# A change to a kernel

A Trainium2 kernel in raw Bass. Each change is traced through the code before it is run; then its result is given, and at the end why.

## The inputs

The reference program's inputs, by name, type and shape:

~~~text
x: float32 [12500, 16]
src: int32 [400000]
dst: int32 [400000]
edge_attr_8: float32 [400000, 8]
node_vec1: float32 [12500, 1]
L0_gnn_W1: float32 [16, 96]
L0_gnn_a_src1: float32 [3, 32]
L0_gnn_a_dst1: float32 [3, 32]
L0_gnn_b1: float32 [96]
L0_gnn_W2: float32 [96, 32]
L0_gnn_a_src2: float32 [1, 32]
L0_gnn_a_dst2: float32 [1, 32]
L0_gnn_b2: float32 [32]
L0_gnn_Wf: float32 [32, 16]
L0_gnn_bf: float32 [16]
L1_gnn_W1: float32 [16, 32]
L1_gnn_b1: float32 [32]
L1_gnn_gamma: float32 [32]
L1_gnn_beta: float32 [32]
L1_gnn_W2: float32 [32, 16]
L1_gnn_b2: float32 [16]
L2_gnn_W1: float32 [64, 32]
L2_gnn_b1: float32 [64]
L2_gnn_W2: float32 [16, 64]
L2_gnn_b2: float32 [16]
L3_gnn_W_msg_tp: float32 [16, 8, 16]
L3_gnn_W_msg_lin: float32 [16, 16]
L3_gnn_W_upd_tp: float32 [16, 16, 16]
L3_gnn_W_upd_lin: float32 [16, 16]
~~~

## The kernel

This version passes the check below. Parts that the changes do not touch are left out, as marked.

~~~python
import numpy as np
import concourse.bass as bass
from concourse import mybir
from contextlib import ExitStack
F32 = mybir.dt.float32
BF16 = mybir.dt.bfloat16
F16 = mybir.dt.float16
I32 = mybir.dt.int32
ALU = mybir.AluOpType
ACT = mybir.ActivationFunctionType
AX = mybir.AxisListType
P = 128
N, E = 12500, 400000
LANE = E // P
CH = 125
NCH = LANE // CH
PAIRS = NCH // 2
GRP = 5
NG = CH // GRP
DG = 4
DC = DG * GRP
SG = NG - DG
SC = SG * GRP
# ... lines 24 to 33 left out
PCH = CH - PC
# ... lines 35 to 42 left out
class Chain:
    def __init__(self, eng, sem):
        self.eng, self.sem, self.n, self.base, self.starts = eng, sem, 0, [], []
# ... lines 46 to 56 left out
    def leave(self, count, per):
        assert self.n - self.starts[-1] == per, (self.n - self.starts[-1], per)
        self.n = self.starts.pop() + count * per
# ... lines 60 to 75 left out
class Ctx:
    def __init__(self, nc, stack):
        self.nc, self.stack, self.count = nc, stack, 0
# ... lines 79 to 82 left out
    def sem(self, name):
        sem = self.stack.enter_context(self.nc.semaphore(name))
        self.stack.callback(self.nc.sync.sem_clear, sem)
        return sem
    def pool_dma_sem(self, name):
        sem = self.stack.enter_context(self.nc.semaphore(name))
# ... lines 89 to 95 left out
def node_linear(k, name, src, w, out, K, M):
    groups = NT // GRP
    with ExitStack() as st:
        c = Ctx(k.nc, st)
        stage = [c.sb(f"{name}_stage{b}", [P, GRP, K]) for b in range(2)]
# ... lines 101 to 103 left out
        staged, transposed, copied, product, evacuated = (
            c.sem(name + s) for s in ("_staged", "_transposed", "_copied", "_product", "_evacuated"))
        with k.nc.Block() as block:
            @block.vector
            def _(v):
                def stage_group(n, b, first=False):
                    if not first:
                        v.wait_ge(transposed, n - 1)
                    v.tensor_copy(stage[b][:, :, :], src[:, cols(n, GRP), :]).then_inc(staged, 1)
# ... lines 113 to 134 left out
            def _(pe):
                def transpose(n, b):
                    pe.wait_ge(staged, n + 1)
                    pe.nop(nofuse=True)
                    for g in range(GRP):
                        mm = pe.transpose(pT[b][:, g * P:(g + 1) * P], stage[b][:, g, :], k.ident[:, :])
                    mm.then_inc(transposed, 1)
                def multiply(n, b, first=False):
                    pe.wait_ge(copied, n + 1)
                    if not first:
# ... lines 145 to 207 left out
def store_nodes(k, name, parts, table):
    with ExitStack() as st:
        c = Ctx(k.nc, st)
        stored = c.sem(name + "_stored")
        with k.nc.Block() as block:
            @block.sync
            def _(s):
                at = 0
                view = table[0:NP, :].rearrange("(t p) f -> p t f", p=P)
# ... lines 217 to 228 left out
def lane_carries(k, name, last, F, order, op, scans):
    with ExitStack() as st:
# ... lines 231 to 237 left out
        got, sent = c.pool_dma_sem(name + "_got"), c.pool_dma_sem(name + "_sent")
        buf, table = k.lanes[0:P, 0:F], k.carried[0:P + 1, 0:F]
        scanned = 2 if op == ALU.add else 3
        with k.nc.Block() as block:
            @block.vector
            def _(v):
# ... lines 244 to 252 left out
                v.wait_ge(got, 16)
                ch(v.tensor_tensor(ends[:, :], ends[:, :], carried[:, :], op))
            @block.gpsimd
            def _(g):
                g.indirect_dma_start(out=ends[:, :], out_offset=None, in_=scans[0:E, :],
                                     in_offset=bass.IndirectOffsetOnAxis(ap=order["mend_from"][:, 0:1], axis=0)
                                     ).then_inc(got, 16)
# ... lines 260 to 265 left out
            def _(s):
                with k.nc.allow_non_contiguous_dma("transpose of a small tile"):
# ... lines 268 to 272 left out
                    s.dma_start(table[0:P, :].rearrange("p f -> f p"), T[:, :]).then_inc(shifted, 16)
                    s.wait_ge(shifted, 16)
                    s.dma_start(carried[1:P, :], table[0:P - 1, :]).then_inc(back, 16)
def mend_tables(k, name, order, first_id):
    tab = k.dram(name + "_tab", [NP, 3])
    with ExitStack() as st:
# ... lines 279 to 281 left out
        to = c.sb(name + "_to", [P, 1])
# ... lines 283 to 289 left out
        got, step = c.pool_dma_sem(name + "_got"), c.sem(name + "_step")
        with k.nc.Block() as block:
            @block.gpsimd
            def _(g):
                g.indirect_dma_start(out=row[:, :], out_offset=None, in_=tab,
                                     in_offset=bass.IndirectOffsetOnAxis(ap=first_id[:, 0:1], axis=0)
                                     ).then_inc(got, 16)
            @block.vector
            def _(v):
                ch = Chain(v, step)
                v.wait_ge(got, 16)
# ... lines 301 to 308 left out
def extract(k, name, scans, order, out, F, op):
    with ExitStack() as st:
# ... lines 311 to 313 left out
        staged, joined = ([c.sem(f"{name}_{s}{b}") for b in range(2)] for s in ("staged", "joined"))
        got = [c.pool_dma_sem(f"{name}_got{b}") for b in range(2)]
        shape = [P, XT, F]
        with k.nc.Block() as block:
            @block.gpsimd
            def _(g):
                def step(i, b, j):
                    g.wait_ge(joined[b], j + 1)
                    g.tensor_copy(si[b][:, :], order["end"][:, cols(i, XT)]).then_inc(staged[b], 1)
                    g.wait_ge(staged[b], j + 1)
                    g.nop(nofuse=True)
                    for t in range(XT):
                        g.indirect_dma_start(out=gs[b][:, t, :], out_offset=None, in_=scans[0:E, :],
                                             in_offset=bass.IndirectOffsetOnAxis(ap=si[b][:, t:t + 1], axis=0)
                                             ).then_inc(got[b], 16)
                with g.Fori(0, NT // XT // 2) as j:
                    step(2 * j, 0, j)
                    step(2 * j + 1, 1, j)
            @block.vector
            def _(v):
                for b in range(2):
                    v.sem_inc(joined[b], 1)
                def step(i, b, j):
                    v.wait_ge(got[b], (j + 1) * (16 * XT))
                    if op == ALU.add:
                        v.tensor_tensor(out[:, cols(i, XT), :], gs[b][:, :, :],
                                        bc(order["some"][:, cols(i, XT)], shape, 2), ALU.mult).then_inc(joined[b], 1)
                    else:
                        v.tensor_tensor(out[:, cols(i, XT), :], gs[b][:, :, :],
                                        bc(order["none_neg"][:, cols(i, XT)], shape, 2), ALU.add).then_inc(joined[b], 1)
                with v.Fori(0, NT // XT // 2) as j:
                    step(2 * j, 0, j)
                    step(2 * j + 1, 1, j)
def spread(k, name, values, F, table, first):
    view = table_view(k, F, E + NP)
    with ExitStack() as st:
        c = Ctx(k.nc, st)
        si = c.sb(name + "_si", [P, XT], I32)
        sv = c.sb(name + "_sv", [P, XT, F])
        staged = c.sem(name + "_staged")
        sent, got = c.pool_dma_sem(name + "_sent"), c.pool_dma_sem(name + "_got")
        with k.nc.Block() as block:
            @block.gpsimd
            def _(g):
                with g.Fori(0, NT // XT) as i:
                    g.tensor_copy(si[:, :], k.by_dst["begin"][:, cols(i, XT)]).then_inc(staged, 1)
                    g.tensor_copy(sv[:, :, :], values[:, cols(i, XT), :]).then_inc(staged, 1)
                    g.wait_ge(staged, 2 * i + 2)
                    g.nop(nofuse=True)
                    for t in range(XT):
                        g.indirect_dma_start(out=view, in_=sv[:, t, :], in_offset=None,
                                             out_offset=bass.IndirectOffsetOnAxis(ap=si[:, t:t + 1], axis=0)
                                             ).then_inc(sent, 16)
                    g.wait_ge(sent, (i + 1) * (16 * XT))
                    g.nop(nofuse=True)
                g.indirect_dma_start(out=first, out_offset=None, in_=table,
                                     in_offset=bass.IndirectOffsetOnAxis(ap=k.first_dst[:, 0:1], axis=0)
                                     ).then_inc(got, 16)
# ... lines 372 to 383 stand in the diff
def setup(k, x, src, dst):
    c = k
    with ExitStack() as st:
        t = Ctx(k.nc, st)
        iota_i = t.sb("iota_i", [P, P], I32)
        part_i = t.sb("part_i", [P, 1], I32)
        part_one = t.sb("part_one", [P, P])
        lane_first = t.sb("lane_first", [P, 1], I32)
        loaded, made, step, whole_out = (t.sem(s) for s in ("su_loaded", "su_made", "su_step", "su_whole"))
        xclear = t.sem("su_xclear")
        with k.nc.Block() as block:
            @block.sync
            def _(s):
                s.dma_start(c.dst_i[:, :], dst.rearrange("(p c) -> p c", p=P)).then_inc(loaded, 16)
                s.dma_start(c.src_i[:, :], src.rearrange("(p c) -> p c", p=P)).then_inc(loaded, 16)
                s.wait_ge(xclear, 2)
                with k.nc.allow_non_contiguous_dma("one value of each lane"):
                    s.dma_start(lane_first[1:P, :],
                                dst.rearrange("(p c) -> p c", p=P)[0:P - 1, LANE - 1:LANE]).then_inc(loaded, 16)
                    s.dma_start(c.first_dst[:, :],
                                dst.rearrange("(p c) -> p c", p=P)[:, 0:1]).then_inc(loaded, 16)
                s.dma_start(c.x[:, 0:FULL, :],
                            x[0:FULL * P, :].rearrange("(t p) f -> p t f", p=P)).then_inc(loaded, 16)
                s.dma_start(c.x[0:REST, FULL, :], x[FULL * P:N, :]).then_inc(loaded, 16)
                s.wait_ge(made, 1)
                s.dma_start(c.by_dst["whole_row"].rearrange("a p -> p a"), c.whole[:, :]).then_inc(whole_out, 16)
                s.wait_ge(whole_out, 16)
            @block.gpsimd
            def _(g):
                g.iota(iota_i[:, :], pattern=[[1, P]], base=0, channel_multiplier=0).then_inc(step, 1)
                g.iota(part_i[:, :], pattern=[[0, 1]], base=0, channel_multiplier=1).then_inc(step, 1)
            @block.vector
            def _(v):
                v.memset(lane_first[:, :], -1).then_inc(xclear, 1)
                v.memset(c.x[:, FULL:NT, :], 0.0).then_inc(xclear, 1)
                v.wait_ge(step, 2)
                ch = Chain(v, step)
                ch.n = 2
                ch(v.tensor_copy(c.iota[:, :], iota_i[:, :]))
                ch(v.tensor_copy(c.part[:, :], part_i[:, :]))
                ch(v.tensor_scalar(c.ident[:, :], c.iota[:, :], c.part[:, 0:1], None, ALU.is_equal))
                ch(v.tensor_scalar(c.before[:, :], c.iota[:, :], c.part[:, 0:1], None, ALU.is_gt))
                ch(v.memset(c.ones[:, :], 1.0))
                ch(v.tensor_copy(c.ident_b[:, :], c.ident[:, :]))
                ch(v.tensor_scalar(c.ident128_b[:, :], c.ident[:, :], float(P), None, ALU.mult))
                ch(v.memset(c.earlier[:, 0:(GRP - 1) * P], 1.0))
                ch(v.tensor_scalar(c.earlier[:, (GRP - 1) * P:], c.iota[:, :], c.part[:, 0:1], None, ALU.is_lt))
                ch(v.memset(c.node_mask[:, :], 1.0))
# ... lines 432 to 438 left out
SPREAD_F = 17
# ... lines 440 to 442 left out
def digits(k, name, src_i, lo, hi):
    with ExitStack() as st:
        t = Ctx(k.nc, st).sb(name + "_t", [P, LANE], I32)
        def body(v, ch):
            ch(v.tensor_scalar(t[:, :], src_i[:, :], P - 1, None, ALU.bitwise_and))
            ch(v.tensor_copy(lo[:, :], t[:, :]))
            ch(v.tensor_scalar(t[:, :], src_i[:, :], 7, None, ALU.logical_shift_right))
# ... lines 450 to 490 left out
                    ch(v.tensor_tensor(ge[:, :, :], bc(pos[:, :], [P, NT, P], 2), bc(lane0[:, :], [P, NT, P], 1),
                                       ALU.is_ge))
                    ch(v.tensor_reduce(lane[:, :], ge[:, :, :], axis=AX.X, op=ALU.add))
                ch(v.tensor_copy(order["end_lane"][:, :], le[:, :]))
                ch(v.tensor_tensor(order["cross"][:, :], le[:, :], ls[:, :], ALU.is_gt))
                ch(v.tensor_tensor(order["cross"][:, :], order["cross"][:, :], order["some"][:, :], ALU.mult))
                v.wait_ge(iotad, 1)
                ch(v.tensor_copy(idf[:, :], idx[:, :]))
                ch(v.tensor_tensor(endf[:, :], start[:, :], idf[:, :], ALU.subtract))
                ch(v.tensor_tensor(endf[:, :], endf[:, :], order["some"][:, :], ALU.mult))
                ch(v.tensor_tensor(endf[:, :], endf[:, :], idf[:, :], ALU.add))
                ch(v.tensor_copy(order["begin"][:, :], endf[:, :]))
def new_order(k, name):
    o = {}
    for f in ("start", "some", "none_neg", "cross", "count"):
        o[f] = k.sb(f"{name}_{f}", [P, NT])
    for f in ("end", "end_lane", "begin"):
        o[f] = k.sb(f"{name}_{f}", [P, NT], I32)
    for f in ("mend_from", "mend_to"):
        o[f] = k.sb(f"{name}_{f}", [P, 1], I32)
    o["whole_row"] = k.dram(f"{name}_whole_row", [1, P])
    return o
def scan_chunk(v, ch, data, keep, carry, F, op=ALU.mult, op1=ALU.add, at=0):
    for f in range(F):
        ch.loose(v.tensor_tensor_scan(data[:, :, at + f], keep, data[:, :, at + f], carry[:, f:f + 1], op, op1))
    ch.wait()
    ch(v.tensor_copy(carry[:, 0:F], data[:, CH - 1, at:at + F]))
def histogram_steps():
    size = 4 * GRP
    steps = [(at, min(size, DC - at), True) for at in range(0, DC, size)] + [(at, min(size, CH - at), False) for at in range(DC, CH, size)]
    return steps, max(n for _, n, _ in steps)
def histograms(k, c, name):
    digits_of = ((k.dst_lo, k.dst_hi), (k.src_lo, k.src_hi))
    counts = (k.by_dst["count"], k.by_src["count"], k.src_direct)
    steps, most = histogram_steps()
    made = [sum(4 * -(-n // GRP) for _, n, _ in steps[0:q + 1]) for q in range(len(steps))]
    oh_lo = [[c.sb(f"{name}_oh_lo{o}{b}", [P, most, P], BF16) for b in range(2)] for o in range(2)]
    oh_hi = [[c.sb(f"{name}_oh_hi{o}{b}", [P, most, NT], BF16) for b in range(2)] for o in range(2)]
    acc = [c.ps(f"{name}_acc{o}", [P, 512]) for o in range(3)]
    cleared, ready, used, counted, zero_made, zeroed = (
        c.sem(name + s) for s in ("_cleared", "_ready", "_used", "_counted", "_zero_made", "_zeroed"))
    zeros = c.sb(name + "_zeros", [P, SPREAD_PIECE])
    def scalar(a):
        a.wait_ge(zero_made, 1)
        flat = k.spread_buf[:].rearrange("(r p f) -> r p f", p=P, f=SPREAD_PIECE)
        for r in range(SPREAD_PIECES):
            a.dma_start(flat[r], zeros[:, :]).then_inc(zeroed, 16)
        a.wait_ge(zeroed, 16 * SPREAD_PIECES)
    def vector_first(v):
# ... lines 540 to 552 stand in the diff
                v.tensor_tensor(oh_hi[o][b][:, part, :], bc(hi[:, at], [P, m, NT], 2),
                                bc(k.iota[:, 0:NT], [P, m, NT], 1), ALU.is_equal).then_inc(ready, 1)
    def vector_last(v):
        v.wait_ge(used, NCH * len(steps) + 2)
        for o in range(3):
            v.tensor_copy(counts[o][:, :], acc[o][:, 0:NT]).then_inc(counted, 1)
    def tensor_first(pe):
        pe.wait_ge(cleared, 1)
        for o in range(3):
            mm = pe.matmul(acc[o][:, 0:NT], oh_lo[0][0][:, 0, :], oh_lo[0][0][:, 1, 0:NT], start=True, stop=True,
                           skip_group_check=True)
        mm.then_inc(used, 2)
    def tensor(pe, i, q, b):
        start, n, direct = steps[q]
        pe.wait_ge(ready, i * made[-1] + made[q])
        for o in range(2):
            for g in range(n):
                mm = pe.matmul(acc[2 if o and direct else o][:, 0:NT], oh_lo[o][b][:, g, :], oh_hi[o][b][:, g, :],
                               start=False, stop=True, skip_group_check=True)
        mm.then_inc(used, 1)
    return LongSteps(vector, tensor, len(steps), 0, vector_first=vector_first, vector_last=vector_last,
                     tensor_first=tensor_first, scalar=scalar)
class LongSteps:
    def __init__(self, vector, tensor, steps, chained, vector_first=None, vector_last=None, tensor_first=None,
                 scalar=None):
        none = lambda eng: None
# ... lines 579 to 587 stand in the diff
class Side:
    def __init__(self, vector, tensor, steps, ranges, vector_first=None, vector_last=None, tensor_first=None,
                 scalar=None, tensor_rows=None):
        none = lambda eng: None
        self.vector, self.tensor, self.steps, self.ranges = vector, tensor, steps, ranges
        self.groups = sum(end - start for start, end, _ in ranges)
        self.vector_first, self.vector_last = vector_first or none, vector_last or none
        self.tensor_first, self.scalar, self.tensor_rows = tensor_first or none, scalar or none, tensor_rows
def gat_gather(k, name, table, F, heads, edges, maxes, carry, side):
    FX = F - heads
    with ExitStack() as st:
        c = Ctx(k.nc, st)
        G = [c.sb(f"{name}_G{b}", [P, CH, F]) for b in range(2)]
        S = [c.sb(f"{name}_S{b}", [P, CH, heads]) for b in range(2)]
        stage = [c.sb(f"{name}_stage{b}", [P, CH], I32) for b in range(2)]
        neg = c.sb(name + "_neg", [P, CH])
        side = side(k, c, name + "h")
        staged = [c.sem(f"{name}_staged{b}") for b in range(2)]
# ... lines 606 to 623 stand in the diff
                    for h in range(heads):
                        ch.loose(v.tensor_tensor_scan(S[b][:, :, h], neg[:, :], G[b][:, :, FX + h],
                                                      carry[:, h:h + 1], ALU.add, ALU.max))
                    ch.wait()
                    v.tensor_copy(carry[:, 0:heads], S[b][:, CH - 1, :]).then_inc(scanned, 1)
                    v.wait_ge(scanned, i + 1)
                over_chunks(v, chunk, ch, 1 + heads + side.chained)
                side.vector_last(v)
            @block.tensor
            def _(pe):
                side.tensor_first(pe)
                over_chunks(pe, lambda i, b, j: side.tensor_chunk(pe, i, b))
            @block.scalar
            def _(a):
                side.scalar(a)
            @block.sync
            def _(s):
                for b in range(2):
                    s.sem_inc(stored[b], 32)
                def chunk(i, b, j):
                    s.wait_ge(scanned, i + 1)
                    s.dma_start(edges.rearrange("p (c f) -> p c f", f=F)[:, cols(i), :],
                                G[b][:, :, :]).then_inc(stored[b], 16)
                    s.dma_start(rows(maxes)[:, cols(i), :], S[b][:, :, :]).then_inc(stored[b], 16)
                over_chunks(s, chunk)
                s.wait_ge(stored[0], 32 * (PAIRS + 2))
                s.wait_ge(stored[1], 32 * (PAIRS + 1))
def gat_weigh(k, name, F, heads, edges, scans, first, carry):
    FX = F - heads
    FO = heads * FX + heads
    with ExitStack() as st:
        c = Ctx(k.nc, st)
        G = [c.sb(f"{name}_G{b}", [P, CH, F]) for b in range(2)]
        X = [c.sb(f"{name}_X{b}", [P, CH, 2 * heads]) for b in range(2)]
        W = [c.sb(f"{name}_W{b}", [P, CH, FO]) for b in range(2)]
        begin = c.sb(name + "_begin", [P, CH])
        e1 = c.sb(name + "_e1", [P, CH, heads])
        loaded = [c.sem(f"{name}_loaded{b}") for b in range(2)]
        stored = [c.sem(f"{name}_stored{b}") for b in range(2)]
        scanned, step, logits, probs = (c.sem(name + s) for s in ("_scanned", "_step", "_logits", "_probs"))
        with k.nc.Block() as block:
            @block.sync
            def _(s):
                for b in range(2):
                    s.sem_inc(stored[b], 16)
                def load(i, b):
                    s.dma_start(G[b][:, :, :],
                                edges.rearrange("p (c f) -> p c f", f=F)[:, cols(i), :]).then_inc(loaded[b], 16)
# ... lines 672 to 689 left out
            def _(v):
                ch = Chain(v, step)
                ch(v.memset(carry[:, 0:FO], 0.0))
                def chunk(i, b, j):
# ... lines 694 to 698 left out
                    scan_chunk(v, ch, X[b], keep, first, 2 * heads)
                    ch(v.tensor_tensor(e1[:, :, :], G[b][:, :, FX:F], X[b][:, :, 0:heads], ALU.add))
# ... lines 701 to 706 left out
                    for h in range(heads):
                        ch.loose(v.tensor_tensor(W[b][:, :, h * FX:(h + 1) * FX], G[b][:, :, 0:FX],
# ... lines 709 to 723 left out
def gcn_gather(k, name, table, values, left, scans, carry, side):
    with ExitStack() as st:
        c = Ctx(k.nc, st)
        G = [c.sb(f"{name}_G{b}", [P, CH, D]) for b in range(2)]
        stage = [c.sb(f"{name}_stage{b}", [P, PCH], I32) for b in range(2)]
        staged = [c.sem(f"{name}_staged{b}") for b in range(2)]
        got = [c.pool_dma_sem(f"{name}_got{b}") for b in range(2)]
        stored = [c.sem(f"{name}_stored{b}") for b in range(2)]
        scanned, step = c.sem(name + "_scanned"), c.sem(name + "_step")
        side = side(k, c, name + "h")
        match = Match(k, c, name + "m", left)
        with k.nc.Block() as block:
            @block.gpsimd
            def _(g):
                over_chunks(g, lambda i, b, j: gather_column_loop(
                    g, k, i, j, b, table, G, stage, staged, stored, 16, got, k.src_i, PCH))
            @block.vector
            def _(v):
# ... lines 742 to 744 left out
                side.vector_first(v)
                def chunk(i, b, j):
                    match.heat(v, i, 0)
                    v.wait_ge(stored[b], (j + 1) * 16)
                    for m in range(max(NB + 1, side.groups)):
# ... lines 750 to 753 left out
                        if m < side.groups:
                            side.vector(v, ch, i, side.ranges[0][0] + m)
                        if 1 <= m <= NB:
                            match.empty(v, G[b], i, m - 1)
                    v.wait_ge(match.emptied, (i + 1) * NB + 2)
                    v.wait_ge(got[b], (j + 1) * (16 * PCH))
                    for f in range(D):
                        ch.loose(v.tensor_tensor_scan(G[b][:, :, f], k.keep_d[:, cols(i)], G[b][:, :, f],
                                                      carry[:, f:f + 1], ALU.mult, ALU.add))
                    ch.wait()
                    v.tensor_copy(carry[:, 0:D], G[b][:, CH - 1, :]).then_inc(scanned, 1)
                    v.wait_ge(scanned, i + 1)
                over_chunks(v, chunk, ch, D + side.groups * side.steps)
                side.vector_last(v)
            @block.tensor
            def _(pe):
                match.tensor_first(pe)
                side.tensor_first(pe)
                def chunk(i, b, j):
                    for m in range(max(NB + 1, side.groups)):
                        if m < side.groups:
                            side.tensor_rows(pe, i, side.ranges[0][0] + m)
                        if m < NB:
                            match.multiply(pe, i, m)
                        if 1 <= m <= NB:
                            match.collapse(pe, i, m - 1)
                        if m < side.groups:
                            side.tensor(pe, i, side.ranges[0][0] + m, False)
                over_chunks(pe, chunk)
            @block.scalar
            def _(a):
                side.scalar(a)
            @block.sync
            def _(s):
                for b in range(2):
                    s.sem_inc(stored[b], 16)
                def chunk(i, b, more=True):
                    if more:
                        for m in range(NB):
                            match.reload(s, i, m)
                    s.wait_ge(scanned, i + 1)
                    s.dma_start(rows(scans)[:, cols(i), :], G[b][:, :, :]).then_inc(stored[b], 16)
                for m in range(NB):
                    match.load(s, 0, m)
                with s.Fori(0, PAIRS) as j:
                    chunk(2 * j, 0)
                    chunk(2 * j + 1, 1)
                chunk(NCH - 1, 0, False)
                s.wait_ge(stored[0], 16 * (PAIRS + 2))
                s.wait_ge(stored[1], 16 * (PAIRS + 1))
def count_in_group(k, c, name):
    per = 3
    steps = -(-SG // per)
    pB = [c.ps(f"{name}_pB{b}", [P, 2048]) for b in range(2)]
    junk = [c.sb(f"{name}_junk{g}", [P, (g + 1) * P]) for g in range(GRP)]
    src_f = c.sb(name + "_src_f", [P, per * GRP])
# ... lines 810 to 820 stand in the diff
                                             scalar=src_f[:, e:e + 1], in1=k.earlier[:, (GRP - 1 - g) * P:],
                                             op0=ALU.is_equal, op1=ALU.mult, accum_out=k.cnt5[:, g:g + 1])
                ch.loose(ins)
            ch.wait()
            ch(v.tensor_copy(k.rank[:, bass.ds(i * CH + DC + group * GRP, GRP)], k.cnt5[:, :]))
        v.sem_inc(used, 1)
    def tensor(pe, i, q, b):
        pe.wait_ge(used, i * steps + q + 1)
        for e in range(len(groups(q)) * GRP):
            at = bass.ds(i * CH + DC + q * per * GRP + e, 1)
            pe.matmul(pB[b][:, e * P:(e + 1) * P], k.src_lo[:, at].to_broadcast([P, P]), k.ident_b[:, :],
                      start=True, stop=False)
            mm = pe.matmul(pB[b][:, e * P:(e + 1) * P], k.src_hi[:, at].to_broadcast([P, P]), k.ident128_b[:, :],
                           start=False, stop=True)
        mm.then_inc(rowed, 1)
    return LongSteps(vector, tensor, steps, steps + SG * (GRP + 1), tensor_first=lambda pe: pe.sem_inc(used, 2))
def count_before_group(k, c, name, q0, groups, table_in):
    pB = c.ps(name + "_pB", [P, 1024])
    pT = c.ps(name + "_pT", [P, 512])
    pR = c.ps(name + "_pR", [P, 512])
    table = k.free_place
    oh_lo = c.sb(name + "_oh_lo", [P, GRP, P], BF16)
    oh_hi = c.sb(name + "_oh_hi", [P, GRP, NT], BF16)
    loT = c.sb(name + "_loT", [P, GRP, P])
    prod = c.sb(name + "_prod", [P, GRP, NT])
    r5 = c.sb(name + "_r5", [P, GRP])
    rowed, hot, hotT, looked, added, copied, ranked = (
        c.sem(name + s) for s in ("_rowed", "_hot", "_hotT", "_looked", "_added", "_copied", "_ranked"))
    def vector(v, ch, i, q):
        n = i * groups + (q - q0)
        at = bass.ds(i * CH + q * GRP, GRP)
        v.wait_ge(added, n + 1)
        v.tensor_tensor(oh_lo[:, :, :], bc(k.src_lo[:, at], [P, GRP, P], 2), bc(k.iota[:, :], [P, GRP, P], 1),
                        ALU.is_equal).then_inc(hot, 1)
        ch(v.tensor_tensor(oh_hi[:, :, :], bc(k.src_hi[:, at], [P, GRP, NT], 2),
                           bc(k.iota[:, 0:NT], [P, GRP, NT], 1), ALU.is_equal))
        v.wait_ge(rowed, n + 1)
        v.tensor_scalar(loT[:, :, :], pB[:, 0:GRP * P].rearrange("p (g q) -> p g q", g=GRP), k.part[:, 0:1], None,
                        ALU.is_equal).then_inc(hotT, 1)
        v.wait_ge(looked, n + 1)
        ch(v.tensor_tensor(prod[:, :, :], pR[:, 0:GRP * NT].rearrange("p (g t) -> p g t", g=GRP), oh_hi[:, :, :],
                           ALU.mult))
        ch(v.tensor_reduce(r5[:, :], prod[:, :, :], axis=AX.X, op=ALU.add))
        v.tensor_tensor(k.rank[:, at], r5[:, :], k.rank[:, at], ALU.add).then_inc(ranked, 1)
        v.wait_ge(ranked, n + 1)
    def tensor_first(pe):
        pe.matmul(pT[:, 0:NT], k.ident[:, :], table_in[:, :], start=True, stop=True,
                  skip_group_check=True).then_inc(added, 1)
    def tensor_rows(pe, i, q):
        for g in range(GRP):
# ... lines 871 to 874 left out
    def tensor(pe, i, q, direct):
# ... lines 876 to 878 left out
        for g in range(GRP):
            mm = pe.matmul(pR[:, g * NT:(g + 1) * NT], loT[:, g, :], table[:, :], start=True, stop=True)
# ... lines 881 to 885 left out
    def scalar(a):
        with a.Fori(0, NCH * groups + 1) as n:
            a.wait_ge(added, n + 1)
            a.activation(table[:, :], pT[:, 0:NT], ACT.Copy).then_inc(copied, 1)
    return Side(vector, tensor, 3, [(q0, q0 + groups, False)], tensor_first=tensor_first, scalar=scalar,
                tensor_rows=tensor_rows)
def scatter_column_loop(g, k, i, j, b, view, M, stage, staged, ready, sent, parts=1):
    g.tensor_copy(stage[b][:, :], k.rank[:, bass.ds(i * CH + DC, SC)]).then_inc(staged[b], 1)
    g.wait_ge(staged[b], j + 1)
    for t in range(SC):
        if parts == 1 and t == 0 or parts > 1 and t % GRP == 0:
            g.wait_ge(ready, i + 1 if parts == 1 else i * NG + (DG + t // GRP + 1))
            g.nop(nofuse=True)
        g.indirect_dma_start(out=view, in_=M[b][:, DC + t, :], in_offset=None,
                             out_offset=bass.IndirectOffsetOnAxis(ap=stage[b][:, t:t + 1], axis=0)
                             ).then_inc(sent[b], 16)
def match_rows(k, name):
    with ExitStack() as st:
# ... lines 904 to 909 left out
        staged, transposed, step, stored = (c.sem(name + s) for s in ("_staged", "_transposed", "_step", "_stored"))
        with k.nc.Block() as block:
            @block.tensor
            def _(pe):
                pe.wait_ge(staged, 1)
# ... lines 915 to 918 left out
            def _(v):
                ch = Chain(v, step)
                v.tensor_copy(src_f[:, :, :], k.src_i[:, :].rearrange("p (i c) -> p i c", c=CH)[:, :, PCH:CH]
                              ).then_inc(staged, 1)
# ... lines 923 to 936 left out
class Match:
    def __init__(self, k, c, name, left):
# ... lines 939 to 944 left out
        self.first = c.sb(name + "_first", [P, MJ])
# ... lines 946 to 953 left out
    def vector_first(self, v, ch, values):
        k = self.k
        ch(v.tensor_scalar(self.first[:, :], k.iota[:, 0:MJ], float(P), k.part[:, 0:1], ALU.mult, ALU.add))
# ... lines 957 to 968 left out
        v.sem_inc(self.masked, 2)
        v.sem_inc(self.emptied, 2)
    def tensor_first(self, pe):
        pe.sem_inc(self.multiplied, 2)
        pe.sem_inc(self.folded, 2)
# ... lines 974 to 982 left out
    def heat(self, v, i, m):
        v.wait_ge(self.rows_in[m], i * 32 + 32)
        v.wait_ge(self.multiplied, i * NB + m + 1)
        for j in range(MJ):
            v.tensor_scalar(self.hot[m % 2][:, j, :], self.row[:, 0, m * BE * P:(m + 1) * BE * P],
                            self.first[:, j:j + 1], None, ALU.is_equal).then_inc(self.heated, 1)
# ... lines 989 to 1015 left out
    def empty(self, v, G, i, m):
# ... lines 1017 to 1019 left out
        v.tensor_copy(G[:, PCH + m * BE:PCH + (m + 1) * BE, :],
# ... lines 1021 to 1046 left out
    def vector(self, v, k, M, i, d, b):
        m = i * DC + d
        at = bass.ds(i * CH + d, 1)
        v.wait_ge(self.added, m + 1)
        v.tensor_tensor(self.oh_lo[b][:, :], k.iota[:, :], k.src_lo[:, at].to_broadcast([P, P]),
                        ALU.is_equal).then_inc(self.made, 1)
        v.tensor_tensor(self.oh_hi[b][:, :], k.iota[:, 0:NT], k.src_hi[:, at].to_broadcast([P, NT]),
                        ALU.is_equal).then_inc(self.hot, 1)
        v.wait_ge(self.hot, m + 5)
        v.tensor_tensor(self.wide[b][:, :, :], bc(self.oh_hi[b][:, :], [P, NT, D], 2),
                        M[:, bass.ds(d, 1), 0:D].to_broadcast([P, NT, D]), ALU.mult).then_inc(self.made, 1)
# ... lines 1058 to 1068 left out
def sheaf_edges(k, name, table, scans, messages, first, carry, w1, b1, w2, b2, direct, wide):
    F = D + 1
    with ExitStack() as st:
        c = Ctx(k.nc, st)
        G = [c.sb(f"{name}_G{b}", [P, CH, F]) for b in range(2)]
# ... lines 1074 to 1076 left out
        stage = [c.sb(f"{name}_stage{b}", [P, CH], I32) for b in range(2)]
# ... lines 1078 to 1091 left out
        staged = [c.sem(f"{name}_staged{b}") for b in range(2)]
        rstaged = [c.sem(f"{name}_rstaged{b}") for b in range(2)]
        got = [c.pool_dma_sem(f"{name}_got{b}") for b in range(2)]
# ... lines 1095 to 1098 left out
        stored = c.sem(name + "_stored")
# ... lines 1100 to 1103 left out
        with k.nc.Block() as block:
            @block.gpsimd
            def _(g):
                def gather(i, b, j):
                    gather_column_loop(g, k, i, j, b, table, G, stage, staged, free, 1, got, k.src_i)
                def scatter(i, b, j):
                    scatter_column_loop(g, k, i, j, b, messages, M, rstage, rstaged, messaged, sent)
                for b in range(2):
                    g.sem_inc(mfree[b], 1)
# ... lines 1113 to 1123 left out
            def _(v):
                for b in range(2):
                    v.sem_inc(free[b], 1)
# ... lines 1127 to 1138 left out
                def chunk(i, b, j, direct_before):
# ... lines 1140 to 1143 left out
                    scan_chunk(v, ch, X[b], keep, first, F)
                    v.wait_ge(got[b], (j + 1) * (16 * CH))
                    def pair_group(q):
                        at = bass.ds(q * GRP, GRP)
                        ch(v.tensor_copy(pair[:, :, 0, :], G[b][:, at, 0:D]))
                        v.tensor_copy(pair[:, :, 1, :], X[b][:, at, 0:D]).then_inc(paired, 1)
                    def evacuate(q):
                        v.wait_ge(vectored, i * NG + q + 1)
# ... lines 1152 to 1154 left out
                    def group_dots(q):
                        at = bass.ds(q * GRP, GRP)
                        ch.loose(v.tensor_tensor(sq[:, :, 0:2, :], V[:, at, :, :], V[:, at, :, :], ALU.mult))
                        ch.loose(v.tensor_tensor(sq[:, :, 2, :], V[:, at, 0, :], G[b][:, at, 0:D], ALU.mult))
# ... lines 1159 to 1163 left out
                    def group_step(q, half=None):
                        v.wait_ge(transposed, i * NG + q + 1)
                        pair_group(q + 1)
                        v.wait_ge(evacuated, i * NG + q)
# ... lines 1168 to 1172 left out
                    v.wait_ge(transposed, i * NG + 1)
# ... lines 1174 to 1182 left out
                    with v.Fori(DC, NG - 1) as q:
                        ch.enter(q - DC, 5)
                        group_step(q)
                        ch.leave(NG - 1 - DC, 5)
                    v.wait_ge(evacuated, i * NG + (NG - 1))
                    group_dots(NG - 2)
                    evacuate(NG - 1)
                    v.wait_ge(evacuated, (i + 1) * NG)
                    group_dots(NG - 1)
# ... lines 1192 to 1203 left out
                    v.tensor_copy(M[b][:, :, D], k.src_i[:, cols(i)]).then_inc(messaged, 1)
                    v.wait_ge(stored, (i + 1) * 16)
                    take_off(A, G[b][:, :, 0:D], 0, dots[:, :, 2])
                    reflect(A, A, 1)
                    v.tensor_tensor(O[:, :, :], A, bc(G[b][:, :, D], [P, CH, D], 2),
# ... lines 1209 to 1216 left out
                per = 2 + F + 1 + 5 * NG + 4 + 2 * (2 + 5) + 1 + D
# ... lines 1218 to 1229 left out
            def _(pe):
                def chunk(i, direct_before):
# ... lines 1232 to 1250 left out
                    def group_step(q, d=None, half=0):
                        hidden_layer(i * NG + q)
                        transpose(i * NG + q + 1)
                        if d is not None:
                            sums.tensor(pe, i - 1, d, half)
                        pe.wait_ge(copied, i * NG + q + 2)
                        vectors(i * NG + q)
                    transpose(i * NG)
# ... lines 1259 to 1262 left out
                    with pe.Fori(DC + 1, NG - 1) as q:
                        group_step(q)
                    hidden_layer(i * NG + (NG - 1))
                    pe.wait_ge(evacuated, i * NG + (NG - 1))
                    vectors(i * NG + (NG - 1))
# ... lines 1268 to 1276 left out
            def _(a):
# ... lines 1278 to 1284 left out
                def chunk(i, b, j):
                    copy(i * NG)
                    with a.Fori(0, NG - 1) as q:
                        relu(i * NG + q)
                        copy(i * NG + q + 1)
                    relu(i * NG + (NG - 1))
                over_chunks(a, chunk)
            @block.sync
            def _(s):
                s.sem_inc(stored, 16)
# ... lines 1295 to 1310 left out
def src_order_scan(k, name, messages, scans, carry, F, find_keep):
    with ExitStack() as st:
        c = Ctx(k.nc, st)
        G = [c.sb(f"{name}_G{b}", [P, SC, F]) for b in range(2)]
# ... lines 1315 to 1317 left out
        stored = [c.sem(f"{name}_stored{b}") for b in range(2)]
# ... lines 1319 to 1321 left out
        with k.nc.Block() as block:
            @block.sync
            def _(s):
                for b in range(2):
                    s.sem_inc(stored[b], 16)
# ... lines 1327 to 1330 left out
                def load(i, b):
                    s.dma_start(G[b][:, :, :], rows(messages, LS)[:, cols(i, SC), :]).then_inc(loaded[b], 16)
# ... lines 1333 to 1352 left out
            def _(v):
# ... lines 1354 to 1358 left out
                def chunk(i, b, j):
                    v.wait_ge(loaded[b], (j + 1) * 16)
                    if find_keep:
                        ids = G[b][:, :, D]
# ... lines 1363 to 1367 left out
                    for f in range(D):
                        ch.loose(v.tensor_tensor_scan(O[b][:, :, f], k.keep_s[:, cols(i, SC)], G[b][:, :, f],
# ... lines 1370 to 1376 left out
def product_edges(k, name, attr, messages, first, w, direct, wide):
    with ExitStack() as st:
# ... lines 1379 to 1397 left out
        with k.nc.Block() as block:
            @block.gpsimd
            def _(g):
                for b in range(2):
                    g.sem_inc(mfree[b], 1)
                def scatter(i, b, j):
                    scatter_column_loop(g, k, i, j, b, messages, M, rstage, rstaged, silued, sent, NG)
# ... lines 1405 to 1412 left out
            def _(v):
                ch = Chain(v, step)
                ch(v.memset(begin[:, :], 0.0))
                def chunk(i, b, j):
# ... lines 1417 to 1420 left out
                    scan_chunk(v, ch, X[b], keep, first, D)
                    def outer_products(q):
                        at = bass.ds(q * GRP, GRP)
                        v.wait_ge(transposed, i * NG + q + 1)
# ... lines 1425 to 1429 left out
                    v.wait_ge(silued, i * NG + DG)
# ... lines 1431 to 1437 left out
                    v.wait_ge(outered, (i + 1) * NG)
                    v.sem_inc(dfree, 1)
                    v.sem_inc(used, 1)
                v.sem_inc(dfree, 2)
# ... lines 1442 to 1445 left out
            def _(pe):
                pe.sem_inc(transposed, 1)
# ... lines 1448 to 1459 left out
                def chunk(i, b, j):
                    with pe.Fori(0, DG + 1) as q:
                        transpose(i * NG + q)
                        multiply(i * NG + q)
                    with pe.Fori(0, DC // 2) as m:
                        for half in range(2):
                            n = i * NG + 2 * m + (DG + 1 + half)
# ... lines 1467 to 1472 left out
            def _(a):
                def chunk(i, b, j):
# ... lines 1475 to 1477 left out
                    with a.Fori(0, NG) as q:
                        n = i * NG + q
# ... lines 1480 to 1500 left out
def program(nc, x, src, dst, attr, w, out):
    with ExitStack() as st:
        k = Ctx(nc, st)
        k.src_i = k.sb("src_i", [P, LANE], I32)
# ... lines 1505 to 1508 left out
        k.before = k.sb("before", [P, P])
# ... lines 1510 to 1520 left out
        first = k.sb("first", [P, SPREAD_F])
# ... lines 1522 to 1535 left out
        with ExitStack() as s12:
            c = Ctx(nc, s12)
            with ExitStack() as s0:
                k.dst_i = Ctx(nc, s0).sb("dst_i", [P, LANE], I32)
                setup(k, x, src, dst)
                digits(k, "ds", k.src_i, k.src_lo, k.src_hi)
            match_rows(k, "mr")
            with ExitStack() as s2:
                k.h2 = Ctx(nc, s2).sb("h2", [P, NT, C2 + 2])
                gat1(k, w, dst, carry, first, y)
                gat2(k, w, carry, first, y)
            gcn(k, w, carry, y, scan16, tab16, tab16b)
        k.keep_s = k.sb("keep_s", [P, LS])
        sheaf(k, w, carry, first, y, scan16, messages)
        product(k, w, carry, first, y, scan16, messages2, attr)
        stored = k.sem("out_stored")
# ... lines 1552 to 1570 left out
def gat1(k, w, dst, carry, first, y):
    nc = k.nc
    F = D + H1
# ... lines 1574 to 1577 left out
    with ExitStack() as st:
# ... lines 1579 to 1618 left out
        for name, order, lane_edges in (("g1o", k.by_dst, LANE), ("g1q", k.by_src, LS)):
            order_tables(k, name, order["count"], order, lane_edges)
        mend_tables(k, "g1m", k.by_dst, k.first_dst)
        gat_between(k, "g1", H1, al, sv, pself, maxes, stab, carry, first)
        gat_weigh(k, "g1w", F, H1, edges, scans, first, carry)
# ... lines 1624 to 1637 left out
def gat_between(k, name, heads, al, sv, pself, maxes, stab, carry, first):
# ... lines 1639 to 1661 left out
    spread(k, name + "p", sv, 2 * heads, stab, first[:, 0:2 * heads])
# ... lines 1663 to 1676 left out
def gat2(k, w, carry, first, y):
    nc = k.nc
    F = C2 + 1
# ... lines 1680 to 1682 left out
    with ExitStack() as st:
# ... lines 1684 to 1693 left out
        gat_between(k, "g2", 1, k.h2[:, :, C2:C2 + 2], sv, pself, maxes, stab, carry, first)
        gat_weigh(k, "g2w", F, 1, edges, scans, first, carry)
# ... lines 1696 to 1726 left out
def gcn(k, w, carry, y, scan16, tab16, tab16b):
    nc = k.nc
    HG = 32
    with ExitStack() as st:
# ... lines 1731 to 1741 left out
        vector_block(k, "cd", lambda v, ch: ch(v.tensor_scalar(
            dinv[:, :], k.by_dst["count"][:, :], 1.0, None, ALU.add)))
        root_inverse(k, "cr", dinv[:, :], dinv[:, :], 1.0)
        def aggregate(name, values, table, side):
            vector_block(k, name + "a", lambda v, ch: ch(v.tensor_tensor(
                xs[:, :, :], values, bc(dinv[:, :], [P, NT, D], 2), ALU.mult)))
            store_nodes(k, name + "b", [xs[:, :, :]], table)
            gcn_gather(k, name + "c", table, xs[:, :, :], agg, scan16, carry, side)
# ... lines 1750 to 1755 left out
        half = SG // 2 + 1
# ... lines 1757 to 1763 left out
        aggregate("c2", y[:, :, :], tab16b, lambda k, c, n: count_before_group(
            k, c, n, DG + half, SG - half, k.free_place))
# ... lines 1766 to 1813 left out
def sheaf(k, w, carry, first, y, scan16, messages):
    nc = k.nc
    tab = k.dram("tab5", [NP, D + 1])
    with ExitStack() as st:
# ... lines 1818 to 1836 left out
        def degrees(v, ch):
            ch(v.tensor_copy(xd[:, :, 0:D], k.x[:, :, :]))
            ch(v.tensor_tensor(xd[:, :, D], k.by_dst["count"][:, :], k.by_src["count"][:, :], ALU.add))
# ... lines 1840 to 1843 left out
        spread(k, "sp", xd, D + 1, tab, first[:, 0:D + 1])
        sheaf_edges(k, "se", tab, scan16, messages, first, carry,
# ... lines 1846 to 1866 left out
def product(k, w, carry, first, y, scan16, messages, attr):
# ... lines 1868 to 1871 left out
    with ExitStack() as st:
# ... lines 1873 to 1885 left out
        spread(k, "pp", k.x, D, tab, first[:, 0:D])
        product_edges(k, "pe", attr, messages, first, wm, direct, (y, agg))
# ... lines 1888 to 1943 left out
~~~

## The check

Each version is built for the chip and then run in the instruction-level simulator with its race detector on. The run must end, and the outputs must be finite and agree with the reference within bounds. A version can fail by a data race, a semaphore race, a deadlock, NaN or inf, wrong values, a read of memory that it has not written, or a refusal by the build. The simulator fills memory that was never written with NaN and refuses most reads of bytes that still belong to an earlier tile.

## Change 1, to the kernel above

~~~diff
--- before.py
+++ after.py
@@ -372,12 +372,14 @@
                 g.wait_ge(got, 16)
 def table_view(k, F, n):
     return k.spread_buf[0:n * F].rearrange("(r f) -> r f", f=F)
-def gather_column_loop(g, k, i, j, b, table, G, stage, staged, freed, credit, got, index, count=CH):
+def gather_column_loop(g, k, i, j, b, table, G, stage, staged, freed, credit, got, index, count=CH, begun=None):
     g.wait_ge(freed[b], (j + 1) * credit)
     g.tensor_copy(stage[b][:, 0:count], index[:, bass.ds(i * CH, count)]).then_inc(staged[b], 1)
     g.wait_ge(staged[b], j + 1)
     g.nop(nofuse=True)
     for t in range(count):
+        if begun and t % GRP == 0:
+            g.sem_inc(begun, 1)
         g.indirect_dma_start(out=G[b][:, t, :], out_offset=None, in_=table,
                              in_offset=bass.IndirectOffsetOnAxis(ap=stage[b][:, t:t + 1], axis=0)
                              ).then_inc(got[b], 16)
@@ -540,13 +542,14 @@
         v.memset(zeros[:, :], 0.0).then_inc(zero_made, 1)
         v.memset(oh_lo[0][0][:, 0:2, :], 0.0).then_inc(cleared, 1)
         v.wait_ge(cleared, 1)
-    def vector(v, ch, i, q, b):
+    def vector(v, ch, i, q, b, landed):
         start, n, _ = steps[q]
         v.wait_ge(used, i * len(steps) + q + 1)
         for first in range(0, n, GRP):
             m = min(GRP, n - first)
             part = slice(first, first + m)
             at = bass.ds(i * CH + start + first, m)
+            landed(start + first + 1)
             for o, (lo, hi) in enumerate(digits_of):
                 v.tensor_tensor(oh_lo[o][b][:, part, :], bc(lo[:, at], [P, m, P], 2),
                                 bc(k.iota[:, :], [P, m, P], 1), ALU.is_equal).then_inc(ready, 1)
@@ -579,9 +582,9 @@
         self.vector, self.tensor, self.steps, self.chained = vector, tensor, steps, chained
         self.vector_first, self.vector_last = vector_first or none, vector_last or none
         self.tensor_first, self.scalar = tensor_first or none, scalar or none
-    def vector_chunk(self, v, ch, i, b):
+    def vector_chunk(self, v, ch, i, b, landed):
         for q in range(self.steps):
-            self.vector(v, ch, i, q, (b * self.steps + q) % 2)
+            self.vector(v, ch, i, q, (b * self.steps + q) % 2, landed)
     def tensor_chunk(self, pe, i, b):
         for q in range(self.steps):
             self.tensor(pe, i, q, (b * self.steps + q) % 2)
@@ -606,18 +609,19 @@
         got = [c.pool_dma_sem(f"{name}_got{b}") for b in range(2)]
         stored = [c.sem(f"{name}_stored{b}") for b in range(2)]
         scanned, step = c.sem(name + "_scanned"), c.sem(name + "_step")
+        begun = c.sem(name + "_begun")
         with k.nc.Block() as block:
             @block.gpsimd
             def _(g):
                 over_chunks(g, lambda i, b, j: gather_column_loop(
-                    g, k, i, j, b, table, G, stage, staged, stored, 32, got, k.src_i))
+                    g, k, i, j, b, table, G, stage, staged, stored, 32, got, k.src_i, begun=begun))
             @block.vector
             def _(v):
                 ch = Chain(v, step)
                 ch(v.memset(carry[:, 0:heads], -BIG))
                 side.vector_first(v)
                 def chunk(i, b, j):
-                    side.vector_chunk(v, ch, i, b)
+                    side.vector_chunk(v, ch, i, b, lambda n: v.wait_ge(begun, i * NG + n // GRP + 1))
                     v.wait_ge(stored[b], (j + 1) * 32)
                     ch(v.tensor_scalar(neg[:, :], k.keep_d[:, cols(i)], 1.0, BIG, ALU.subtract, ALU.mult))
                     v.wait_ge(got[b], (j + 1) * (16 * CH))
@@ -810,11 +814,12 @@
     rowed, used = c.sem(name + "_rowed"), c.sem(name + "_used")
     def groups(q):
         return range(q * per, min(SG, (q + 1) * per))
-    def vector(v, ch, i, q, b):
+    def vector(v, ch, i, q, b, landed):
         n = len(groups(q)) * GRP
         ch(v.tensor_copy(src_f[:, 0:n], k.src_i[:, bass.ds(i * CH + DC + q * per * GRP, n)]))
         v.wait_ge(rowed, i * steps + q + 1)
         for a, group in enumerate(groups(q)):
+            landed(group * CH // SG + 1)
             for g in range(GRP):
                 e = a * GRP + g
                 ins = v.scalar_tensor_tensor(out=junk[g][:, :], in0=pB[b][:, a * GRP * P:(e + 1) * P],
~~~

### Trace

1. The diff, hunk by hunk.
- `gather_column_loop` gains `begun=None` and, for `t % GRP == 0`, a Pool `g.sem_inc(begun, 1)` before the gather.
- `histograms.vector` gains `landed` and calls `landed(start + first + 1)` before the one-hot writes.
- `LongSteps.vector_chunk` takes and forwards `landed`.
- `gat_gather` creates the semaphore `begun`, passes it to Pool, and passes `lambda n: v.wait_ge(begun, i * NG + n // GRP + 1)` to the side.
- `count_in_group.vector` gains `landed` and calls `landed(group * CH // SG + 1)` after the `rowed` wait.
No buffer, PSUM bank, operand or shape changes.

2. Constants. `LANE = 400000 // 128 = 3125`, `CH = 125`, so `NCH = 25` and `PAIRS = 12`. `GRP = 5`, so `NG = 25`, `DG = 4`, `DC = 20`, `SG = 21`, `SC = 105`.

3. How many increments does Pool make in one chunk? `gat_gather` leaves `count=CH`, so `t` runs 0..124 and `t % 5 == 0` holds at 0, 5, ..., 120: 25 increments, equal to `NG`. After chunk i the total is (i+1)*25: 25 after chunk 0, 325 after chunk 12, 625 after chunk 24. Within chunk i, value `i*25 + m + 1` is reached just before gather t = 5m.

4. What does the histogram side wait for? `histogram_steps` gives size 20: (0,20,True), then starts 20, 40, 60, 80, 100 with 20 columns each, and (120,5,False). That is 7 steps, with `first` going 0, 5, 10, 15, so `start + first` is 0, 5, ..., 120. The argument is that plus 1, and `(5m + 1) // 5 = m`. First trip of chunk 0: value 1. Start 60, first 10, chunk 12: 300 + 14 + 1 = 315, below that chunk's 325. Last trip of chunk 24: 600 + 24 + 1 = 625, exactly the total. No wait asks for a value beyond its own chunk.

5. What does the counting side wait for? `per = 3`, `steps = 7`, and groups run 0..20. Group 0: argument 1, value i*25 + 1. Group 10: 1250 // 21 = 59, argument 60, 60 // 5 = 12, value i*25 + 13. Group 20: 2500 // 21 = 119, argument 120, 120 // 5 = 24, value i*25 + 25. The sequence is nondecreasing and ends at the chunk's total. An off-by-one to 26 would need an argument of 125, which group 20 does not give.

6. Can the new edge from Pool to Vector close a cycle? Pool chunk i waits on `freed[b]`, which is `stored[b]`, for (j+1)*32. Sync seeds each with `s.sem_inc(stored[b], 32)`, so chunks 0 and 1 start without Vector. Chunk 2 (b = 0, j = 1) needs 64, meaning the two stores of chunk 0, each adding 16; those wait for `scanned >= 1`. Vector raises that at the end of its chunk 0, for which it needs `begun` up to 25, all made by Pool chunk 0. Generally Vector chunk i needs Pool chunk i, and Pool chunk i needs Vector chunk i-2. The edge steps backwards by two chunks, so no cycle. For the last chunk 24 (b = 0, j = 12), Pool needs 13*32 = 416, which is the seed plus the stores of the twelve chunks 0..22; those are complete without Vector chunk 24.

7. Do other waits reach Pool through Vector? Pool's `staged[b]` is raised by its own `tensor_copy`. The gathers post to `got[b]`; `gather_column_loop` has no wait on it inside the chunk. The Tensor side waits on `ready` or `rowed`, and Vector on `used` or `rowed`; these pair Vector with Tensor only. In the counting side, `tensor_first` adds 2 to `used`, then the matmuls run ahead at most two steps; a Vector delayed on `begun` merely delays `used`, and Tensor never holds up Pool. The scalar zeroing waits on `zero_made`, raised in `vector_first` before any `begun` wait. The shared Vector/GpSimd SBUF port is held for one instruction at most per the Trainium skill's SBUF page, and a waiting Vector holds none.

8. Does the name `landed` promise data that is not there? `begun` is raised by a sequencer operation before a gather is issued, so it says nothing of landed data. What do the instructions behind it read? Histograms read `lo`, `hi` and `k.iota`; counting reads `pB`, `src_f`, `k.earlier`, `k.cnt5` and `k.src_i`. None touch `G` or `stage`. The `G` reads stay behind `v.wait_ge(got[b], (j + 1) * (16 * CH))`. So no access is made earlier and no data ordering leans on `begun`. The scan's stores wait as before.

9. Is an old ordering removed? `v.wait_ge(used, ...)` still precedes the `oh_lo` writes, and `v.wait_ge(rowed, ...)` still precedes the `pB` reads. `ready` still receives 2 per five-column part, so `made` is unchanged. PSUM accesses keep their order.

10. Could different increments meet one `begun` wait? Only Pool increments it, by 1, in program order on one sequencer. A value identifies one increment. The clear comes from `Ctx.sem` as a callback on the stack, after the Block; Vector's last wait is 625 for both sides, so every increment has been observed by then. A semaphore is created per `gat_gather` call, and starts from zero after the earlier clear.

11. Does the Chain bookkeeping shift? `over_chunks(v, chunk, ch, 1 + heads + side.chained)` counts instructions passed through `ch`. The lambda calls `v.wait_ge` directly, so counts hold: counting keeps `steps + SG * (GRP + 1)`. In counting, the first `landed` follows `rowed`, giving two waits in a row; `gcn_gather` already prints two in a row before a scan (`match.emptied`, then `got[b]`), so nothing new in form.

12. Python details. The lambda captures `i` of the current `chunk` call and is used at once, so late binding is harmless; `n` is an ordinary integer and `i * NG + ...` has the form used in `sheaf_edges`. `begun and ...` relies on the semaphore object being truthy; its class is not printed, but the object is never None. `gcn_gather` and `sheaf_edges` omit `begun`, get None, and issue as before. `NG` is module level. `over_chunks` and the calls that choose the sides are left out.

13. Neighbours of the new Pool instruction: `g.nop(nofuse=True)` still directly follows the `staged` wait, so the first gather stays behind it on the in-order sequencer, with the increment between. It carries no data meaning, so early firing is harmless.

14. Weighing: no fault was found. The riskiest addition is the Vector wait on `begun`, which could hang if a count ran past its chunk; `group * CH // SG + 1` topping out at 120 and `t % GRP == 0` giving 25 per chunk close that, and `s.sem_inc(stored[b], 32)` starts the loop. What remains is small: the unprinted loop helper and register use. The forecast is a pass.

Verdict before the run: it passes the check (chance of passing: 92 in 100).

### Result

The version passed the check. It also gave the right result on a Trainium2 chip.

## Why change 1 passed

A near version failed with a semaphore race:

~~~text
SemaphoreRace: DVE (I-44942) waits for semaphore $129 g1g_got0 >= 16, which can be met by Pool (I-581) (incremented it to 16) and also by Pool (I-629) (incremented it to 272): on hardware the wait may pass after either.
~~~

From that version to this one (the hunks that bear on the fault; 3 others are left out):

~~~diff
--- before.py
+++ after.py
@@ -379,4 +379,6 @@
     g.nop(nofuse=True)
     for t in range(count):
+        if begun and t % GRP == 0:
+            g.sem_inc(begun, 1)
         g.indirect_dma_start(out=G[b][:, t, :], out_offset=None, in_=table,
                              in_offset=bass.IndirectOffsetOnAxis(ap=stage[b][:, t:t + 1], axis=0)
@@ -609,9 +610,10 @@
         stored = [c.sem(f"{name}_stored{b}") for b in range(2)]
         scanned, step = c.sem(name + "_scanned"), c.sem(name + "_step")
+        begun = c.sem(name + "_begun")
         with k.nc.Block() as block:
             @block.gpsimd
             def _(g):
                 over_chunks(g, lambda i, b, j: gather_column_loop(
-                    g, k, i, j, b, table, G, stage, staged, stored, 32, got, k.src_i))
+                    g, k, i, j, b, table, G, stage, staged, stored, 32, got, k.src_i, begun=begun))
             @block.vector
             def _(v):
@@ -620,5 +622,5 @@
                 side.vector_first(v)
                 def chunk(i, b, j):
-                    side.vector_chunk(v, ch, i, b, lambda n: v.wait_ge(got[b], j * (16 * CH) + 16 * n))
+                    side.vector_chunk(v, ch, i, b, lambda n: v.wait_ge(begun, i * NG + n // GRP + 1))
                     v.wait_ge(stored[b], (j + 1) * 32)
                     ch(v.tensor_scalar(neg[:, :], k.keep_d[:, cols(i)], 1.0, BIG, ALU.subtract, ALU.mult))
~~~

The new wait could most easily have broken in what it counts. In the near version the lambda read `v.wait_ge(got[b], j * (16 * CH) + 16 * n)`, a partial count of a semaphore that up to 125 gathers in flight all raise by 16. The message names it: `g1g_got0 >= 16` can be met by Pool (I-581), which took it to 16, and also by Pool (I-629), which took it to 272, the 17th increment of 16. The Trainium skill's DMA page states the same: with DMAs sharing one semaphore, early completions of a later one can fill the count, so a partial value does not say which has landed.

The passing version waits on `begun`, raised by `g.sem_inc(begun, 1)` on Pool's sequencer alone, in program order, so each value belongs to one increment. `got[b]` is now awaited only at `(j + 1) * (16 * CH)`, the full total of the chunk's gathers; Pool's next use of that buffer waits on `stored[b]`, behind the scan, so no later gather can fill it.

`begun` promises nothing about landed data, and needs to promise nothing: the side's instructions that it paces do not read `G`, and the scan that does still waits for the full `got[b]`. It gives 25 increments a chunk and is awaited at most at (i+1)*25, and Pool chunk i needs Vector chunk i-2, with chunks 0 and 1 starting without Vector, so it cannot hang.

The trace in hindsight. The forecast was right. Step 10 decided it, with steps 3 to 6 against a hang and step 8 for the data. Step 9 is false: "`ready` still receives 2 per five-column part". Two `tensor_tensor` calls for each of two `o` give 4, as in `4 * -(-n // GRP)`; `made` is unchanged all the same. Step 7 is false: "Tensor never holds up Pool". Pool waits on `stored[b]`, which follows `scanned`, which follows Vector's waits on Tensor; that chain goes two chunks back, so it closes no cycle. The same step says that the Tensor side "waits on `ready` or `rowed`", which is also false: in `count_in_group` Tensor waits on `used` and raises `rowed`; the pairing of Vector with Tensor holds all the same. The other counts (325, 315, 625, 416, 120) recompute. Step 12 left the truth value of `begun` and the unprinted `over_chunks` open; the pass settles both for the simulator, and the chip run gave the right result.

To carry over. When a wait is added to pace one engine by another's stream of DMAs, check whether its value is a partial count of a semaphore that several DMAs in flight raise; an increment by the issuing sequencer gives an unambiguous count, but only of issue, so check that nothing behind the wait reads the DMA's data without still waiting for the full count.
